# A change to a kernel

A Trainium2 kernel in raw Bass. Each change is traced through the code before it is run; then its result is given, and at the end why.

## The inputs

The reference program's inputs, by name, type and shape:

~~~text
x: float32 [4096, 256]
src: int32 [65536]
dst: int32 [65536]
edge_attr_16: float32 [65536, 16]
edge_weight: float32 [65536]
L0_gnn_vn_emb0: float32 [256]
L0_gnn_We: float32 [5, 16, 256]
L0_gnn_be: float32 [5, 256]
L0_gnn_W1: float32 [5, 256, 512]
L0_gnn_b1: float32 [5, 512]
L0_gnn_W2: float32 [5, 512, 256]
L0_gnn_b2: float32 [5, 256]
L0_gnn_bn_g: float32 [5, 256]
L0_gnn_bn_b: float32 [5, 256]
L0_gnn_bn_m: float32 [5, 256]
L0_gnn_bn_v: float32 [5, 256]
L0_gnn_Wv1: float32 [4, 256, 256]
L0_gnn_bv1: float32 [4, 256]
L0_gnn_vn_g: float32 [4, 256]
L0_gnn_vn_b: float32 [4, 256]
L0_gnn_vn_m: float32 [4, 256]
L0_gnn_vn_v: float32 [4, 256]
L0_gnn_Wv2: float32 [4, 256, 256]
L0_gnn_bv2: float32 [4, 256]
L1_gnn_W_rel: float32 [256, 256]
L1_gnn_b_rel: float32 [256]
L1_gnn_W_root: float32 [256, 256]
L1_gnn_gamma: float32 [256]
L1_gnn_beta: float32 [256]
L2_gnn_W: float32 [256, 256]
L2_gnn_att_src: float32 [8, 32]
L2_gnn_att_dst: float32 [8, 32]
L2_gnn_bias: float32 [256]
L3_gnn_W1: float32 [256, 256]
L3_gnn_b1: float32 [256]
L3_gnn_W2: float32 [256, 256]
L3_gnn_b2: float32 [256]
L3_gnn_W3: float32 [256, 256]
L3_gnn_b3: float32 [256]
~~~

## The kernel

This version passes the check below. Parts that the changes do not touch are left out, as marked.

~~~python
import numpy as np
import concourse.bass as bass
from concourse import mybir
from contextlib import ExitStack
F32 = mybir.dt.float32
I32 = mybir.dt.int32
ALU = mybir.AluOpType
ACT = mybir.ActivationFunctionType
AX = mybir.AxisListType
P = 128
N = 4096
D = 256
# ... lines 13 to 18 left out
NB = N // P
# ... lines 20 to 28 left out
GW = D + HEADS
AW = D + HEADS + 1
# ... lines 31 to 35 left out
def build(nc, x, src, dst, edge_attr, edge_weight, vn_emb0, We, be, W1, b1, W2, b2, bn_g, bn_b, bn_m, bn_v,
# ... lines 37 to 39 left out
    with ctx:
# ... lines 41 to 44 left out
        def sem(name):
            return ctx.enter_context(nc.semaphore(name))
        tables = [nc.dram_tensor(f"node_table{n}", [N, D], F32, kind="Internal").ap() for n in range(2)]
        node_table = tables[0]
# ... lines 49 to 51 left out
        H = sb("H", [P, NB * D])
        AGG = sb("AGG", [P, NB * AW])
        Y = sb("Y", [P, NB * D])
# ... lines 55 to 58 left out
        S = sb("S", [P, U, P])
# ... lines 60 to 87 left out
        tab = sb("tab", [P, 2, GW])
# ... lines 89 to 93 left out
        stats = sb("stats", [P, NB, 6])
        mv = sb("mv", [P, NB, 2])
        rstd = sb("rstd", [P, NB])
        eps = sb("eps", [P, 1])
# ... lines 98 to 115 left out
        run, last, pen = (stk_f[:, n * P:n * P + P] for n in (5, 6, 7))
# ... lines 117 to 146 left out
        runsT = sem("runsT")
        picks_ready = sem("picks_ready")
        t_in = sem("t_in")
        t_done = sem("t_done")
        t_copied = sem("t_copied")
# ... lines 152 to 157 stand in the diff
        tab_ready = sem("tab_ready")
        stored = [sem("stored0"), sem("stored1")]
        loads_seen = sem("loads_seen")
        a_made = sem("a_made")
        a_turned = sem("a_turned")
# ... lines 163 to 170 left out
        nd = nc.vector.alloc_register("units_dve")
        npe = nc.tensor.alloc_register("units_pe")
        na_dve, nb_dve = (nc.vector.alloc_register(f"n{c}_dve") for c in "ab")
        na_pe, nb_pe, nx_pe = (nc.tensor.alloc_register(f"n{c}_pe") for c in "abx")
        na_act = nc.scalar.alloc_register("na_act")
        lo_dve = [nc.vector.alloc_register(f"lo{q}_dve") for q in range(OB)]
# ... lines 177 to 184 stand in the diff
            return ap.rearrange("p a b -> p (a b)")
        def copied(o, i):
            return nc.vector.tensor_scalar(o, i, 1.0, None, ALU.mult)
        def row_bcast(ap):
            return ap.partition_broadcast(P)
        def span_of(eng, h):
            v = eng.value_load(span_row[0:1, bass.ds(2 * h, 1)], min_val=NB, max_val=NB * NB + NB - 1)
# ... lines 192 to 196 left out
        def units(eng, lo, cnt, unit):
            unit(lo, True)
            with eng.If(cnt > 1):
                with eng.Fori(1, cnt) as j:
                    unit(nc.s_assert_within(lo + j, 0, NB - 1,
                                            skip_runtime_bounds_check_because="lo + cnt <= NB") if lo is not None
                         else None, False)
        def one_hots(dve, h, blk, c, g):
            dve.wait_ge(onehot_used, c + 4 * g + 4)
            nc.vector.scalar_tensor_tensor(
                S[:, 4 * g:4 * g + 4, :], iota[:, :].unsqueeze(1).to_broadcast([P, 4, P]),
                block_start[:, bass.ds(blk, 1)],
                dst_f[:, bass.ds(U * h + 4 * g, 4)].unsqueeze(2).to_broadcast([P, 4, P]), ALU.add, ALU.is_equal
# ... lines 210 to 212 left out
        def next_indices(act, k, i, ob, scores=None):
# ... lines 214 to 217 left out
            nc.scalar.copy(idx[:, U * ob:U * ob + U],
                           src_i[:, bass.ds(nc.s_assert_within(
# ... lines 220 to 222 left out
        def gather_octet(pool, k, i, ob, table, gw, behind=0):
            pool.wait_ge(octet_free, NO * k + OB * i + 1 + ob + behind)
            pool.wait_ge(idx_ready, NO * k + OB * i + ob + 1)
            pool.sem_inc(idx_seen, 1)
            for q in range(U * ob, U * ob + U):
                nc.gpsimd.indirect_dma_start(
                    ring[:, q, 0:gw], None, table,
                    bass.IndirectOffsetOnAxis(ap=idx[:, q:q + 1], axis=0)).then_inc(gathered[q], 16)
        def gather_rows(pool, k, table, gw, behind=0):
            if k == 0:
                gather_octet(pool, 0, 0, OB - 1, table, gw)
            with pool.Fori(1 if k == 0 else 0, NG) as i:
                for ob in range(OB):
                    gather_octet(pool, k, i, ob, table, gw, behind)
        def edge_pass(kind, k, loads=None, first_work=None, first_dve=None, side=None):
            with nc.Block() as block:
                @block.sync
                def _(sp):
                    if loads:
# ... lines 242 to 248 stand in the diff
                        first_work[0](pe)
                    with pe.Fori(0, NG) as i:
                        for ob in range(OB):
                            h = OB * i + ob
                            cnt = pe.value_load(span_row[0:1, bass.ds(2 * h + 1, 1)], min_val=1, max_val=NB)
                            def unit(_, first):
# ... lines 255 to 269 left out
                                pe.reg_add(npe, npe, U)
# ... lines 271 to 275 left out
                def _(act):
                    if first_work:
                        first_work[1](act)
                    with act.Fori(0, NG) as i:
                        for ob in range(OB):
                            for q in range(U * ob, U * ob + U):
                                if kind == WEIGHTED:
                                    act.wait_ge(gathered[q], 16 * (NG * k + i + 1))
                                    nc.scalar.activation(ring[:, q, 0:D], ring[:, q, 0:D], ACT.Copy,
                                                         scale=weight[:, bass.ds(RING * i + q, 1)]
# ... lines 286 to 290 left out
                def _(dve):
                    nc.vector.memset(AGG[:, :], 0.0)
                    nc.vector.memset(psA[:, 0:D], 0.0)
                    dve.reg_mov(last_blk, 0)
# ... lines 295 to 299 left out
                    def add_sums():
                        b = nc.s_assert_within(dve.snap(last_blk), 0, NB - 1,
                                               skip_runtime_bounds_check_because="a unit's block")
                        a = AGG[:, bass.ds(b * AW, D)]
                        return nc.vector.tensor_tensor(a, a, psA[:, 0:D], ALU.add)
                    with dve.Fori(0, NG) as i:
                        for ob in range(OB):
                            h = OB * i + ob
                            lo, cnt = span_of(dve, h)
                            def unit(blk, first):
# ... lines 310 to 315 left out
                                dve.reg_mov(last_blk, blk)
                                dve.reg_add(nd, nd, U)
# ... lines 318 to 324 left out
        def message_pass(l, loads, loads_behind, first_work, w2, own_loads, next_be):
            Hc, Hn = (H, Y) if l % 2 == 0 else (Y, H)
            tmp = shared[:, 8 * D:9 * D]
            def block_of(t, b, pitch=D):
                return t[:, bass.ds(b * pitch, D)]
            def a_block(b):
                return nc.s_assert_within(b, 0, NB - 1, skip_runtime_bounds_check_because="a block of the octet")
            with nc.Block() as block:
                @block.sync
                def _(sp):
                    seen = loads(sp)
                    with sp.Fori(0, NG) as i:
                        for ob in range(OB):
                            o = NO * l + OB * i + ob
                            sp.wait_ge(encoded, U * (o + 1))
                            sp.dma_start(stk[:, ob, :], stack_table[bass.ds((OB * i + ob) * P, P), :]
# ... lines 341 to 344 left out
                def _(pool):
                    gather_rows(pool, l, tables[l % 2], D)
                @block.tensor
                def _(pe):
# ... lines 349 to 386 left out
                    with pe.Fori(0, NG) as i:
                        for ob in range(OB):
# ... lines 389 to 394 left out
                            cnt = pe.value_load(span_row[0:1, bass.ds(2 * h + 1, 1)], min_val=1, max_val=NB)
                            def unit(first):
# ... lines 397 to 407 left out
                                pe.reg_add(npe, npe, U)
                            unit(True)
                            with pe.If(cnt > 1):
                                with pe.Fori(1, cnt):
# ... lines 412 to 417 left out
                                    pe.reg_add(nf_pe, nf_pe, 1)
# ... lines 419 to 427 left out
                    for s in (f_turned, f_turned, f_hid, f_hid, f_result):
                        pe.sem_inc(s, 1)
                    pe.reg_add(nf_pe, nf_pe, 3)
                @block.scalar
                def _(act):
                    nc.scalar.copy(whole(AGG, D, AW), whole(Hc)).then_inc(sums_start, 1)
                    first_work[1](act)
                    for r in done_act:
                        act.reg_mov(r, 0)
                    def relu(n):
# ... lines 438 to 440 left out
                        for j in range(4):
                            ins = nc.scalar.activation(hT[:, 0, P * j:P * j + P], psO[:, P * j:P * j + P],
                                                       ACT.Relu, bias=b1_col[:, j:j + 1])
# ... lines 444 to 447 left out
                        nc.scalar.copy(tT[:, 0, :], psT[:, 0:D]).then_inc(f_copied, 1)
                    def move(n, b1, b2):
                        act.wait_ge(f_tab, n)
                        if next_be is not None:
                            act.dma_start(tables[(l + 1) % 2][bass.ds(b2 * P, P), :], tab[:, 0, 0:D]
# ... lines 453 to 458 stand in the diff
                            for q in range(U * ob, U * ob + U):
                                act.wait_ge(pre_added, NT * l + RING * i + q + U + 1)
                                nc.scalar.activation(ring[:, q, 0:D], ring[:, q, 0:D], ACT.Relu
                                                     ).then_inc(message, 1)
                            next_indices(act, l, i, ob)
                            with act.If(cnt > 1):
                                with act.Fori(1, cnt) as j:
                                    n = act.snap(nf_act)
# ... lines 467 to 472 stand in the diff
                    n = act.snap(nf_act)
# ... lines 474 to 488 stand in the diff
                    act.sem_inc(loads_seen, 1)
                @block.vector
                def _(dve):
                    nc.vector.memset(psA[:, 0:D], 0.0)
# ... lines 493 to 498 stand in the diff
                    def last():
                        return a_block(dve.snap(last_blk))
                    def add_sums():
                        a = block_of(AGG, last(), AW)
                        return nc.vector.tensor_tensor(a, a, psA[:, 0:D], ALU.add)
                    def scaled(n):
                        dve.wait_ge(f_result, n)
                        nc.vector.tensor_tensor(tmp, psV[:, 0:D], bias_row[:, :], ALU.add).then_inc(f_used, 1)
# ... lines 507 to 514 stand in the diff
                            dve.wait_ge(f_stored, n * 16)
                            nc.vector.tensor_tensor(tab[:, 0, 0:D], hn, next_be[:, :], ALU.add).then_inc(f_tab, 1)
                            nc.vector.tensor_tensor(hn, hn, vn[:, :], ALU.add)
                        else:
                            nc.vector.tensor_tensor(hn, tmp, block_of(Hc, b), ALU.add)
                            dve.drain()
# ... lines 521 to 527 stand in the diff
                            o = NO * l + h
                            lo, cnt = span_of(dve, h)
                            for u in range(U):
                                q = U * ob + u
                                dve.wait_ge(gathered[q], 16 * (NG * l + i + 1))
# ... lines 533 to 536 left out
                            def unit(blk):
# ... lines 538 to 543 left out
                                dve.reg_add(nd, nd, U)
                            unit(lo)
                            dve.reg_mov(last_blk, lo)
                            with dve.If(cnt > 1):
                                with dve.Fori(1, cnt) as j:
                                    n = dve.snap(nf_dve)
                                    b = a_block(lo + j)
                                    scaled(n)
# ... lines 552 to 558 stand in the diff
                                    dve.reg_add(nf_dve, nf_dve, 1)
                                    dve.drain()
                    c = dve.snap(nd)
                    n = dve.snap(nf_dve)
                    scaled(n)
                    dve.wait_ge(onehot_used, c + U)
                    dve.wait_ge(unit_added, c + U)
# ... lines 566 to 581 stand in the diff
            final = n == 2
            def block_of(t, b, pitch=D):
                return t[:, bass.ds(b * pitch, D)]
            def a_block(b):
                return nc.s_assert_within(b, 0, NB - 1, skip_runtime_bounds_check_because="a block of the octet")
            with nc.Block() as block:
# ... lines 588 to 592 left out
                def _(pool):
                    gather_rows(pool, k, tables[n % 2], D, 1)
                @block.tensor
                def _(pe):
# ... lines 597 to 610 left out
                    with pe.Fori(0, NG) as i:
                        for ob in range(OB):
                            h = OB * i + ob
                            cnt = pe.value_load(span_row[0:1, bass.ds(2 * h + 1, 1)], min_val=1, max_val=NB)
                            def unit(first):
# ... lines 616 to 629 left out
                                pe.reg_add(npe, npe, U)
                            unit(True)
                            with pe.If(cnt > 1):
                                with pe.Fori(1, cnt):
# ... lines 634 to 638 left out
                                    pe.reg_add(nf_pe, nf_pe, 1)
                    if not final:
# ... lines 641 to 644 left out
                        pe.sem_inc(f_turned, 1)
                        pe.sem_inc(f_result, 1)
                    pe.reg_add(nf_pe, nf_pe, 2)
                @block.scalar
                def _(act):
                    nc.scalar.copy(whole(AGG, D, AW), whole(Y)).then_inc(sums_start, 1)
                    act.reg_mov(done_act[0], 0)
                    act.reg_mov(done_act[1], 0)
                    def copy(m):
                        if final:
                            act.wait_ge(f_in, m)
                            nc.scalar.activation(rstd[:, 0:1], mv[:, 0, 1:2],
                                                 ACT.Sqrt, bias=eps[:, 0:1]).then_inc(f_copied, 1)
# ... lines 658 to 660 left out
                    def move(m, b):
                        act.wait_ge(f_tab, m)
                        act.dma_start((out if final else tables[(n + 1) % 2])[bass.ds(b * P, P), :], tab[:, 0, 0:D]
                                      ).then_inc(f_stored, 16)
                    with act.Fori(0, NG) as i:
                        for ob in range(OB):
                            lo, cnt = span_of(act, OB * i + ob)
                            next_indices(act, k, i, ob)
                            with act.If(cnt > 1):
                                with act.Fori(1, cnt) as j:
                                    m = act.snap(nf_act)
                                    copy(m)
                                    move(m, a_block(act.snap(done_act[0])))
                                    act.reg_mov(done_act[0], a_block(lo + j - 1))
                                    act.reg_add(nf_act, nf_act, 1)
                    m = act.snap(nf_act)
                    copy(m)
                    move(m, a_block(act.snap(done_act[0])))
                    if not final:
                        act.drain()
                        act.sem_inc(f_copied, 1)
                    move(m + 1, NB - 1)
                    act.reg_add(nf_act, nf_act, 2)
                    act.wait_ge(f_stored, act.snap(nf_act) * 16)
                    act.sem_inc(loads_seen, 1)
                @block.vector
                def _(dve):
                    nc.vector.memset(psA[:, 0:D], 0.0)
                    dve.reg_mov(last_blk, 0)
                    dve.reg_mov(done_dve[0], 0)
                    if final:
                        nc.vector.tensor_tensor(whole(H), whole(H), over(bias), ALU.add)
                    dve.drain()
                    dve.wait_ge(sums_start, L + n + 1)
                    def last():
                        return a_block(dve.snap(last_blk))
                    def dinv_of(b):
                        return dinv[:, bass.ds(b, 1)]
                    def add_sums():
                        a = block_of(AGG, last(), AW)
                        return nc.vector.tensor_tensor(a, a, psA[:, 0:D], ALU.add)
                    def put_in(m, b):
                        a = block_of(AGG, b, AW)
                        if final:
                            nc.vector.scalar_tensor_tensor(a, a, dinv_of(b), block_of(H, b), ALU.mult, ALU.add)
                            dve.drain()
                            nc.vector.bn_stats(stats[:, 0, :], a)
                            dve.drain()
                            nc.vector.bn_aggr(mv[:, 0, :], stats[:, 0, :]).then_inc(f_in, 1)
                        else:
                            dve.wait_ge(f_turned, m)
                            nc.vector.scalar_tensor_tensor(tin[:, 0, :], a, dinv_of(b), bias, ALU.mult, ALU.add
                                                           ).then_inc(f_in, 1)
                    def finish(m, b):
                        if final:
                            dve.wait_ge(f_copied, m)
                            nc.vector.reciprocal(rstd[:, 0:1], rstd[:, 0:1])
                            dve.drain()
                            dve.wait_ge(f_stored, m * 16)
                            nc.vector.tensor_scalar(tab[:, 0, 0:D], block_of(AGG, b, AW),
                                                    mv[:, 0, 0:1], rstd[:, 0:1],
                                                    ALU.subtract, ALU.mult).then_inc(f_tab, 1)
                        else:
                            dve.wait_ge(f_result, m)
                            nc.vector.tensor_scalar(block_of(Y, b), psO[:, 0:D], dinv_of(b), None, ALU.mult
                                                    ).then_inc(f_used, 1)
                            dve.drain()
                            dve.wait_ge(f_stored, m * 16)
                            copied(tab[:, 0, 0:D], block_of(Y, b)).then_inc(f_tab, 1)
                    with dve.Fori(0, NG) as i:
                        for ob in range(OB):
                            h = OB * i + ob
                            lo, cnt = span_of(dve, h)
                            def unit(blk):
# ... lines 735 to 740 left out
                                dve.reg_add(nd, nd, U)
                            unit(lo)
                            dve.reg_mov(last_blk, lo)
                            with dve.If(cnt > 1):
                                with dve.Fori(1, cnt) as j:
                                    m = dve.snap(nf_dve)
                                    b = a_block(lo + j)
                                    unit(b)
                                    dve.drain()
                                    finish(m, a_block(dve.snap(done_dve[0])))
                                    put_in(m, last())
                                    dve.reg_mov(done_dve[0], last_blk)
                                    dve.reg_mov(last_blk, b)
                                    dve.reg_add(nf_dve, nf_dve, 1)
# ... lines 755 to 766 left out
                    if not final:
                        dve.sem_inc(f_in, 1)
                    dve.reg_add(nf_dve, nf_dve, 2)
        def max_pass(k):
            with nc.Block() as block:
# ... lines 772 to 775 left out
                def _(sp):
                    with sp.Fori(0, NG) as i:
                        for ob in range(OB):
# ... lines 779 to 783 left out
                            sp.sem_inc(octet_free, 1)
                @block.tensor
                def _(pe):
                    with pe.Fori(0, NG) as i:
                        for g in range(GR):
# ... lines 789 to 795 left out
                            nc.tensor.transpose(psE[:, 1536:1536 + P], last[:, :], ident[:, :]).then_inc(runsT, 1)
# ... lines 797 to 824 left out
                def _(dve):
# ... lines 826 to 853 left out
                    with dve.Fori(0, 2 * NG if GR == 2 else NG) as n:
# ... lines 855 to 887 left out
                        nc.vector.tensor_tensor(run[:, :], run[:, :], last[:, :], ALU.mult).then_inc(runs_ready, 1)
# ... lines 889 to 907 left out
        def attend_pass(loads):
# ... lines 909 to 933 left out
            with nc.Block() as block:
# ... lines 935 to 1042 left out
                def _(dve):
# ... lines 1044 to 1074 left out
                    def exponents(i, ob):
# ... lines 1076 to 1087 left out
                        nc.vector.tensor_tensor(al[:, :, :], al[:, :, :], found[:, :, HEADS:2 * HEADS],
                                                ALU.subtract).then_inc(logits, 1)
# ... lines 1090 to 1094 left out
                    with dve.Fori(0, NG) as i:
                        for ob in range(OB):
                            h = OB * i + ob
                            dve.wait_ge(exps, h + 1)
                            for u in range(U):
                                q = U * ob + u
                                hv = ring[:, q, 0:D].rearrange("p (h c) -> p h c", h=HEADS)
                                nc.vector.tensor_tensor(
                                    hv, hv, ring[:, q, D:GW].unsqueeze(2).to_broadcast([P, HEADS, C]),
                                    ALU.mult).then_inc(weighed, 1)
# ... lines 1105 to 1110 left out
                            dve.reg_add(nb_dve, nb_dve, U)
                            def again(j, second):
# ... lines 1113 to 1117 left out
                                dve.reg_mov(last_blk, b)
                                dve.reg_add(nb_dve, nb_dve, U)
# ... lines 1120 to 1143 left out
        def node_phase(m, pre, post, store=None, st=0, pool_post=None, weights=wa_sb, width=D, act_table=None,
# ... lines 1145 to 1151 left out
            with nc.Block() as block:
                @block.sync
                def _(sp):
# ... lines 1155 to 1157 left out
                    if store:
# ... lines 1159 to 1161 left out
                        sp.sem_inc(loads_seen, 1)
# ... lines 1163 to 1171 left out
                def _(dve):
                    def before(b, q, hb):
# ... lines 1174 to 1180 left out
                    staged(dve, before, rest, after)
# ... lines 1182 to 1236 left out
        def blk(t, b, w=D, pitch=D):
            return t[:, bass.ds(b * pitch, w)] if not isinstance(b, int) else t[:, b * pitch:b * pitch + w]
# ... lines 1239 to 1254 left out
        node_view = node_table.rearrange("(b p) f -> p b f", p=P)
        dst_in, src_in, features_in, weight_in = sem("dst_in"), sem("src_in"), sem("features_in"), sem("weight_in")
        x_in, first_rows = [sem(f"x_in{c}") for c in range(4)], sem("first_rows")
        scratch = flat(w1_sb[:, :, :])
        iota_t = scratch[:, 0:P].bitcast(I32)
        start_t = scratch[:, P:P + NB].bitcast(I32)
        with nc.Block() as block:
# ... lines 1262 to 1275 left out
            def _(pe):
                pe.reg_mov(npe, 0)
                pe.sem_inc(octet_free, OB - 1)
                pe.sem_inc(rows_used, OB)
                pe.sem_inc(onehot_used, U)
                pe.sem_inc(encoded, OB * U)
                pe.sem_inc(unit_added, U)
                pe.sem_inc(pre_added, U)
                pe.sem_inc(scoresT, GR)
                for s in (a_turned, a_copied, a_found, b_used, b_used, b_added):
                    pe.sem_inc(s, U)
                pe.sem_inc(stored[0], 16)
                pe.sem_inc(stored[1], 16)
                for s in (t_in, t_done, t_copied, o_done, o_used):
                    pe.sem_inc(s, 2)
# ... lines 1291 to 1296 stand in the diff
                act.reg_mov(nf_act, 1)
                act.dma_start(vn[:, :], row_bcast(vn_emb0)).then_inc(first_rows, 16)
                act.dma_start(be_row[:, :], row_bcast(be[0])).then_inc(first_rows, 16)
                for c in range(4):
                    act.dma_start(whole(H)[:, 8 * c:8 * c + 8, :],
                                  x.rearrange("(b p) f -> p b f", p=P)[:, 8 * c:8 * c + 8, :]).then_inc(x_in[c], 16)
            @block.vector
            def _(dve):
                dve.reg_mov(nd, 0)
                dve.reg_mov(nf_dve, 1)
                for t in (psO, psV):
                    nc.vector.memset(t[:, :], 0.0)
# ... lines 1309 to 1314 stand in the diff
        blk_t = scratch[:, 2 * P:2 * P + NT].bitcast(I32)
        pairs_t = flat(w2_odd[:, :, :])
        on_vector([
            lambda: nc.vector.tensor_copy(iota[:, :], iota_t),
            lambda: nc.vector.tensor_copy(block_start[:, :], start_t),
# ... lines 1320 to 1348 left out
        on_vector([
# ... lines 1350 to 1359 left out
            lambda: nc.vector.tensor_scalar(mixed, last_of, -1.0, NB - 1.0, ALU.mult, ALU.add),
            lambda: nc.vector.scalar_tensor_tensor(last_of, mixed, flag, last_of, ALU.mult, ALU.add),
            lambda: nc.vector.scalar_tensor_tensor(mixed, first_of, flag, first_of, ALU.mult, ALU.subtract),
            lambda: nc.vector.tensor_tensor(last_of, last_of, mixed, ALU.add),
            lambda: nc.vector.tensor_scalar_add(last_of, last_of, 1.0),
            lambda: nc.vector.scalar_tensor_tensor(mixed, last_of, float(NB), mixed, ALU.mult, ALU.subtract),
# ... lines 1366 to 1399 left out
        def load_we(sp, l):
# ... lines 1401 to 1405 left out
            sp.sem_inc(loads_seen, 1)
        def at(t, l):
            return t[bass.ds(l, 1)].squeeze(0) if not isinstance(l, int) else t[l]
# ... lines 1409 to 1435 left out
        with nc.Block() as block:
            @block.gpsimd
            def _(pool):
                pool.wait_ge(first_table, 16 * 4)
                for ob in range(OB - 1):
                    gather_octet(pool, 0, 0, ob, node_table, D)
            @block.vector
            def _(dve):
# ... lines 1444 to 1448 left out
                for c in range(4):
                    dve.wait_ge(x_in[c], 16)
                    nc.vector.tensor_tensor(blocks(Y, c), blocks(H, c), over(be_row[:, :], 8), ALU.add
                                            ).then_inc(table_made, 1)
                dve.wait_ge(features_in, 16)
                for hp in range(NO // 2):
                    if hp % 8 == 4:
                        nc.vector.tensor_tensor(blocks(H, hp // 8), blocks(H, hp // 8), over(vn[:, :], 8), ALU.add)
# ... lines 1457 to 1466 left out
                    then(nc.vector.tensor_tensor(mid, ea, hb, ALU.subtract))
                    then(nc.vector.tensor_copy(mb, mid))
                    then(nc.vector.tensor_tensor(lo3, mid, mb, ALU.subtract))
# ... lines 1470 to 1505 left out
            def _(sp):
# ... lines 1507 to 1510 left out
                for c in range(4):
                    sp.wait_ge(table_made, c + 1)
                    sp.dma_start(node_view[:, 8 * c:8 * c + 8, :], whole(Y)[:, 8 * c:8 * c + 8, :]
# ... lines 1514 to 1520 left out
                sp.sem_inc(loads_seen, 1)
# ... lines 1522 to 1525 left out
        def layer(l, last_layer):
# ... lines 1527 to 1529 left out
            def loads(sp):
                for o, i in copies:
                    sp.dma_start(o, i).then_inc(layer_loaded, 16)
                def seen(sp):
                    sp.wait_ge(layer_loaded, 16 * len(copies) * (l + 1))
                    sp.sem_inc(loads_seen, 1)
                return seen
            def first_pe(pe):
                if not last_layer:
                    now = H if l % 2 == 0 else Y
# ... lines 1540 to 1556 left out
                pe.sem_inc(parts_seen, 1)
            def first_act(act):
                act.wait_ge(early_loaded, 16 * 7 * (l + 1))
                ins = nc.scalar.activation(rows[:, 0, :], rows[:, 0, :], ACT.Sqrt, bias=eps[:, 0:1])
                if not last_layer:
                    act.wait_ge(virtual_loaded, 16 * 8 * (l + 1))
                    ins = nc.scalar.activation(vrows[:, 0, :], vrows[:, 0, :], ACT.Sqrt, bias=eps[:, 0:1])
                ins.then_inc(roots, 1)
            def first_dve(dve):
# ... lines 1566 to 1571 left out
                chain(lambda: nc.vector.tensor_copy(ab, we_rep[:, :]),
                      lambda: nc.vector.tensor_tensor(b_, we_rep[:, :], ab, ALU.subtract),
                      lambda: nc.vector.tensor_copy(bb, b_),
                      lambda: nc.vector.tensor_tensor(c, b_, bb, ALU.subtract),
                      lambda: nc.vector.tensor_scalar(a, ab, wpart[:, 0:1], None, ALU.mult),
                      lambda: nc.vector.scalar_tensor_tensor(a, bb, wpart[:, 1:2], a, ALU.mult, ALU.add))
                nc.vector.scalar_tensor_tensor(we_stk[:, :], c, wpart[:, 2:3], a, ALU.mult, ALU.add
                                               ).then_inc(we_split, 1)
                dve.wait_ge(roots, l + 1)
                chain(lambda: nc.vector.reciprocal(rows[:, 0, :], rows[:, 0, :]),
                      lambda: nc.vector.tensor_tensor(scale_row[:, :], rows[:, 0, :], rows[:, 1, :], ALU.mult),
                      lambda: nc.vector.tensor_tensor(bias_row[:, :], rows[:, 4, :], rows[:, 2, :], ALU.subtract),
                      lambda: nc.vector.tensor_tensor(bias_row[:, :], bias_row[:, :], scale_row[:, :], ALU.mult),
                      lambda: nc.vector.tensor_tensor(bias_row[:, :], bias_row[:, :], rows[:, 3, :], ALU.add),
                      lambda: nc.vector.tensor_tensor(w2[:, :, :], w2[:, :, :], over(scale_row[:, :], 4), ALU.mult))
                if last_layer:
                    return
                chain(lambda: nc.vector.reciprocal(vrows[:, 0, :], vrows[:, 0, :]),
                      lambda: nc.vector.tensor_tensor(scale_row[:, :], vrows[:, 0, :], vrows[:, 1, :], ALU.mult),
                      lambda: nc.vector.tensor_tensor(vrows[:, 2, :], vrows[:, 4, :], vrows[:, 2, :], ALU.subtract),
                      lambda: nc.vector.tensor_tensor(vrows[:, 2, :], vrows[:, 2, :], scale_row[:, :], ALU.mult),
# ... lines 1593 to 1596 left out
                nc.vector.tensor_scalar(vtT, psT[:, 0:D], 1.0, None, ALU.mult).then_inc(vn_dve, 1)
                dve.wait_ge(vn_pe, VPE * l + 3)
                chain(lambda: nc.vector.tensor_tensor(vtin, psO[:, 0:D], scale_row[:, :], ALU.mult),
# ... lines 1600 to 1602 left out
                nc.vector.tensor_scalar(vtT, psT[:, 0:D], 1.0, None, ALU.mult).then_inc(vn_dve, 1)
# ... lines 1604 to 1607 left out
                dve.sem_inc(firsts_done, 1)
# ... lines 1609 to 1611 left out
        def block_stats(b):
            return nc.vector.bn_stats(flat(stats[:, :, :])[:, bass.ds(b * 6, 6)] if not isinstance(b, int)
                                      else stats[:, b, :], blk(AGG, b, D, AW))
        def node_rows(b):
            return node_table[bass.ds(b * P, P), :] if not isinstance(b, int) else node_table[b * P:b * P + P, :]
# ... lines 1617 to 1623 left out
        def layer_norm(store=None, t=AGG, pitch=AW):
            n = norms[0]
            norms[0] += 1
            half = NB // 2
            with nc.Block() as block:
                @block.vector
                def _(dve):
                    for b in range(NB):
                        ins = nc.vector.bn_aggr(mv[:, b, :], stats[:, b, :])
                    dve.drain().then_inc(aggregated, 1)
                    dve.wait_ge(root_ready, n + 1)
                    nc.vector.reciprocal(rstd[:, :], rstd[:, :])
                    dve.drain()
                    nc.vector.scalar_tensor_tensor(shift[:, :], mv[:, :, 0:1].rearrange("p b o -> p (b o)"), -1.0,
                                                   rstd[:, :], ALU.mult, ALU.mult)
                    dve.drain().then_inc(norm_ready, 1)
                    for b in range(0, NB, 2):
                        nc.vector.tensor_scalar(H[:, D * b:D * b + D], t[:, pitch * b:pitch * b + D],
                                                mv[:, b, 0:1], rstd[:, b:b + 1], ALU.subtract, ALU.mult
                                                ).then_inc(norm_done, 1)
                @block.scalar
                def _(act):
                    act.wait_ge(aggregated, n + 1)
                    nc.scalar.activation(rstd[:, :], mv[:, :, 1:2].rearrange("p b o -> p (b o)"),
                                         ACT.Sqrt, bias=eps[:, 0:1]).then_inc(root_ready, 1)
                    act.wait_ge(norm_ready, n + 1)
                    for b in range(1, NB, 2):
                        nc.scalar.activation(H[:, D * b:D * b + D], t[:, pitch * b:pitch * b + D], ACT.Identity,
                                             bias=shift[:, b:b + 1], scale=rstd[:, b:b + 1]
                                             ).then_inc(norm_done_act, 1)
                @block.sync
                def _(sp):
                    if store:
                        for c in range(4):
                            sp.wait_ge(norm_done, half * n + half // 4 * (c + 1))
                            sp.wait_ge(norm_done_act, half * n + half // 4 * (c + 1))
                            b = NB // 4 * c
                            sp.dma_start(store[:, b:b + NB // 4, :], whole(H)[:, b:b + NB // 4, :]
                                         ).then_inc(norm_stored, 16)
                        norms_stored[0] += 4 * 16
                        sp.wait_ge(norm_stored, norms_stored[0])
        norm_done_act = sem("norm_done_act")
        norms_stored = [0]
        def on_both(*steps, stats_too=False):
            cut = 21
            with nc.Block() as block:
# ... lines 1670 to 1681 left out
                def _(pool):
                    for step in steps:
                        step(nc.gpsimd, cut, NB)
                        pool.drain()
                    pool.sem_inc(pool_rows, 1)
# ... lines 1687 to 1693 stand in the diff
        att_rows = tT2[:, :, :]
        weights_in, weights_turned, weights_copied = sem("weights_in"), sem("weights_turned"), sem("weights_copied")
        root_in, root_turned, root_copied = sem("root_in"), sem("root_turned"), sem("root_copied")
        root_done, root_used = sem("root_done"), sem("root_used")
        attention_in = sem("attention_in")
# ... lines 1699 to 1726 left out
        def pair(t, i):
            return t[:, bass.ds(nc.s_assert_within(i & (NG - 1), 0, NG - 1,
                                                   skip_runtime_bounds_check_because="the low bits") * (2 * D), 2 * D)]
        def root_start(act):
            for t in (root_copied, root_done, root_used):
                act.sem_inc(t, 1)
            nc.scalar.copy(flat(tin[:, :, :]), H[:, 0:2 * D]).then_inc(root_in, 1)
# ... lines 1734 to 1751 left out
        def root_act(act, i, ob):
            if ob == 1:
                act.wait_ge(root_turned, i + 1)
                act.wait_ge(root_done, i + 1)
                nc.scalar.copy(flat(tT[:, :, :]), psT[:, 0:2 * D]).then_inc(root_copied, 1)
            if ob == 3:
                nc.scalar.copy(flat(tin[:, :, :]), pair(H, i + 1)).then_inc(root_in, 1)
        def root_dve(dve, i, ob):
            if ob == 3:
                dve.wait_ge(root_done, i + 2)
                nc.vector.tensor_tensor(pair(Y, i).rearrange("p (b f) -> p b f", f=D),
# ... lines 1763 to 1767 left out
        def pre_second(dve, b, q):
            return copied(tin[:, q, :], blk(AGG, b, D, AW))
        def to_agg(dve, b, q):
            return nc.vector.tensor_tensor(blk(AGG, b, D, AW), result_of(q), blk(Y, b), ALU.add)
# ... lines 1772 to 1777 left out
        on_vector([lambda: nc.vector.tensor_scalar(scale_row[:, :], psA[:, 0:D], 1.0 / N, None, ALU.mult)])
# ... lines 1779 to 1781 left out
        with nc.Block() as block:
            @block.vector
            def _(dve):
                for g in dve_groups:
                    r = sums(GRP * g, GRP * g + GRP)
                    nc.vector.tensor_tensor(r, r, over(scale_row[:, :], GRP), ALU.subtract).then_inc(squares_dve, 1)
                prod = tin2[:, :, :]
                for r, scores in ((0, D), (1, D + HEADS)):
                    nc.vector.tensor_tensor(prod, hT[:, :, 0:D], att_rows[:, r:r + 1, :].to_broadcast([P, 2, D]),
                                            ALU.mult)
# ... lines 1792 to 1797 left out
            def _(pool):
                for g in pool_groups:
                    r = sums(GRP * g, GRP * g + GRP)
                    nc.gpsimd.tensor_tensor(r, r, over(scale_row[:, :], GRP), ALU.subtract).then_inc(squares_pool, 1)
            @block.scalar
            def _(act):
                for g in range(NB // GRP):
# ... lines 1805 to 1808 left out
                    nc.scalar.activation(rows_of(Y, GRP * g, GRP * g + GRP), sums(GRP * g, GRP * g + GRP), ACT.Square
                                         ).then_inc(squared, 1)
            @block.tensor
            def _(pe):
                for b in range(NB):
                    if b % GRP == 0:
                        pe.wait_ge(squared, b // GRP + 1)
                    nc.tensor.matmul(psV[:, 0:D], ones[:, :], Y[:, D * b:D * b + D],
                                     start=(b == 0), stop=(b == NB - 1))
        on_scalar([lambda: nc.scalar.activation(scale_row[:, :], psV[:, 0:D], ACT.Sqrt, bias=eps[:, 0:1],
                                                scale=1.0 / N)])
        on_vector([lambda: nc.vector.reciprocal(scale_row[:, :], scale_row[:, :]),
                   lambda: nc.vector.tensor_tensor(scale_row[:, :], scale_row[:, :], rows[:, 0, :], ALU.mult)])
        def relu(e, b0, b1):
            return e.tensor_scalar(sums(b0, b1), sums(b0, b1), 0.0, None, ALU.max)
        def add_h(e, b0, b1):
            return e.tensor_tensor(sums(b0, b1), sums(b0, b1), rows_of(H, b0, b1), ALU.add)
        def relu_add(e, b0, b1):
            if e is nc.vector:
                return e.scalar_tensor_tensor(sums(b0, b1), sums(b0, b1), 0.0, rows_of(H, b0, b1), ALU.max, ALU.add)
# ... lines 1829 to 1831 left out
        on_both(lambda e, b0, b1: e.tensor_tensor(sums(b0, b1), sums(b0, b1), over(scale_row[:, :], b1 - b0),
                                                  ALU.mult),
                lambda e, b0, b1: e.tensor_tensor(sums(b0, b1), sums(b0, b1), over(rows[:, 1, :], b1 - b0), ALU.add),
                relu_add, relu_add, stats_too=True)
        layer_norm()
        def pre_h(dve, b, q):
            return copied(tin[:, q, :], blk(H, b))
        def post_att(dve, b, q):
            r = result_of(q, GW + HEADS)
            for n, scores in enumerate((a_src, a_dst)):
                nc.vector.tensor_copy(blk(flat(scores[:, :, :]), b, HEADS, HEADS),
                                      r[:, D + HEADS * n:D + HEADS * n + HEADS])
            return copied(tab[:, q, :], r[:, 0:GW])
        def table_att(act, b, q):
            return nc.scalar.copy(blk(Y, b), tab[:, q, 0:D])
        def store_att(sp, b, q):
            t = att_table[bass.ds(b * P, P), :] if not isinstance(b, int) else att_table[b * P:b * P + P, :]
            return sp.dma_start(t, tab[:, q, :])
# ... lines 1850 to 1852 left out
        aS, aD, aM, eS = (flat(t[:, :, :]) for t in (a_src, a_dst, a_max, ex_self))
        both = stk_f[:, 8 * P:8 * P + NB * 2 * HEADS].rearrange("p (b h) -> p b h", b=NB)
        W2 = 2 * HEADS
        on_vector([
            lambda: nc.vector.tensor_tensor(aM, aM, aD, ALU.add),
            lambda: nc.vector.scalar_tensor_tensor(aM, aM, 0.2, aM, ALU.mult, ALU.max),
# ... lines 1859 to 1861 left out
            lambda: nc.vector.tensor_tensor(both, both, tgt[:, :, 0:W2], ALU.subtract),
            lambda: nc.vector.tensor_copy(tgt[:, :, W2:2 * W2], both),
            lambda: nc.vector.tensor_tensor(both, both, tgt[:, :, W2:2 * W2], ALU.subtract),
            lambda: nc.vector.tensor_copy(tgt[:, :, 2 * W2:3 * W2], both),
            lambda: nc.vector.tensor_tensor(eS, aS, aD, ALU.add),
            lambda: nc.vector.scalar_tensor_tensor(eS, eS, 0.2, eS, ALU.mult, ALU.max),
            lambda: nc.vector.tensor_tensor(eS, eS, aM, ALU.subtract),
# ... lines 1869 to 1929 left out
~~~

## The check

Each version is built for the chip and then run in the instruction-level simulator with its race detector on. The run must end, and the outputs must be finite and agree with the reference within bounds. A version can fail by a data race, a semaphore race, a deadlock, NaN or inf, wrong values, a read of memory that it has not written, or a refusal by the build. The simulator fills memory that was never written with NaN and refuses most reads of bytes that still belong to an earlier tile. The race detector takes semaphore waits and drains, with what follows from them, as order. Queue order serves between TensorE's matmuls and transposes, except in the row-tile case below; on another engine it does not order a compute instruction's write after an earlier compute instruction's read, whatever the distance. It also counts as data races, when nothing orders them, two engines on one PSUM bank and 32-partition quadrant, reads included; two matmuls from different row tiles of one tiling mode into one bank and quadrant; and two Pool instructions in which different Q7 cores both read or both write the same 16 partitions, the cores being counted from each operand's start partition. A wait on an engine's compute instruction covers its earlier compute instructions. Most reads of SBUF or PSUM bytes last written under another tensor's name are refused, padding included.

## Change 1, to the kernel above

~~~diff
--- before.py
+++ after.py
@@ -152,6 +152,7 @@
         f_in, f_turned, f_copied, f_hid = sem("f_in"), sem("f_turned"), sem("f_copied"), sem("f_hid")
         f_relu, f_result, f_used = sem("f_relu"), sem("f_result"), sem("f_used")
         f_tab, f_stored = sem("f_tab"), sem("f_stored")
+        n_in, n_root, n_tab, n_stored = sem("n_in"), sem("n_root"), sem("n_tab"), sem("n_stored")
         sums_start = sem("sums_start")
         o_done = sem("o_done")
         o_used = sem("o_used")
@@ -177,8 +178,9 @@
         cnt_dve = [nc.vector.alloc_register(f"cnt{q}_dve") for q in range(OB)]
         cnt_pe = [nc.tensor.alloc_register(f"cnt{q}_pe") for q in range(OB)]
         last_blk = nc.vector.alloc_register("last_block")
-        done_dve = [nc.vector.alloc_register(f"done{n}_dve") for n in range(2)]
-        done_act = [nc.scalar.alloc_register(f"done{n}_act") for n in range(2)]
+        done_dve = [nc.vector.alloc_register(f"done{n}_dve") for n in range(3)]
+        done_act = [nc.scalar.alloc_register(f"done{n}_act") for n in range(3)]
+        nn_dve, nn_act = (e.alloc_register("nn") for e in (nc.vector, nc.scalar))
         nf_dve, nf_pe, nf_act = (e.alloc_register("nf") for e in (nc.vector, nc.tensor, nc.scalar))
         nf16_dve, nf16_act = (e.alloc_register("nf16") for e in (nc.vector, nc.scalar))
         def flat(ap):
@@ -242,7 +244,7 @@
                         loads(sp)
                 @block.gpsimd
                 def _(pool):
-                    gather_rows(pool, k, node_table, D)
+                    gather_rows(pool, k, tables[1], D)
                 @block.tensor
                 def _(pe):
                     if first_work:
@@ -453,6 +455,17 @@
                                           ).then_inc(f_stored, 16)
                         else:
                             act.dma_start(tab[:, 0, 0:D], x[bass.ds(b1 * P, P), :]).then_inc(f_stored, 16)
+                    def norm_step(b):
+                        if next_be is None:
+                            k = act.snap(nn_act)
+                            act.wait_ge(n_tab, k)
+                            act.dma_start(tables[(l + 1) % 2][bass.ds(b * P, P), :], tab[:, 1, 0:D]
+                                          ).then_inc(n_stored, 16)
+                            act.wait_ge(n_in, k)
+                            nc.scalar.activation(rstd[:, 0:1], mv[:, 0, 1:2], ACT.Sqrt, bias=eps[:, 0:1]
+                                                 ).then_inc(n_root, 1)
+                            act.reg_add(nn_act, nn_act, 1)
+                    act.reg_mov(nn_act, 1)
                     with act.Fori(0, NG) as i:
                         for ob in range(OB):
                             lo, cnt = span_of(act, OB * i + ob)
@@ -467,6 +480,8 @@
                                     relu(n)
                                     copy(n)
                                     move(n, a_block(act.snap(done_act[0])), a_block(act.snap(done_act[1])))
+                                    norm_step(a_block(act.snap(done_act[2])))
+                                    act.reg_mov(done_act[2], done_act[1])
                                     act.reg_mov(done_act[1], done_act[0])
                                     act.reg_mov(done_act[0], a_block(lo + j - 1))
                                     act.reg_add(nf_act, nf_act, 1)
@@ -474,15 +489,23 @@
                     relu(n)
                     copy(n)
                     move(n, a_block(act.snap(done_act[0])), a_block(act.snap(done_act[1])))
+                    norm_step(a_block(act.snap(done_act[2])))
                     relu(n + 1)
                     act.drain()
                     act.sem_inc(f_copied, 2)
                     move(n + 1, NB - 1, a_block(act.snap(done_act[0])))
+                    norm_step(a_block(act.snap(done_act[1])))
                     if next_be is not None:
                         move(n + 2, None, NB - 1)
                     else:
                         act.wait_ge(f_stored, (n + 2) * 16)
                         act.sem_inc(f_stored, 16)
+                        norm_step(a_block(act.snap(done_act[0])))
+                        act.wait_ge(n_tab, act.snap(nn_act))
+                        act.dma_start(tables[(l + 1) % 2][(NB - 1) * P:NB * P, :], tab[:, 1, 0:D]
+                                      ).then_inc(n_stored, 16)
+                        act.wait_ge(n_stored, act.snap(nn_act) * 16 + 16)
+                        act.sem_inc(loads_seen, 1)
                     act.sem_inc(f_relu, 2)
                     act.reg_add(nf_act, nf_act, 3)
                     act.wait_ge(f_stored, act.snap(nf_act) * 16)
@@ -493,6 +516,7 @@
                     dve.reg_mov(last_blk, 0)
                     for r in done_dve:
                         dve.reg_mov(r, 0)
+                    dve.reg_mov(nn_dve, 1)
                     dve.drain()
                     first_work[2](dve)
                     dve.wait_ge(sums_start, l + 1)
@@ -507,8 +531,21 @@
                     def put_in(n, b):
                         dve.wait_ge(f_turned, n)
                         copied(tin[:, 0, :], block_of(AGG, b, AW)).then_inc(f_in, 1)
-                    def finish(n, b):
+                    def normalise(b):
+                        k = dve.snap(nn_dve)
                         hn = block_of(Hn, b)
+                        dve.wait_ge(n_root, k)
+                        nc.vector.reciprocal(rstd[:, 0:1], rstd[:, 0:1])
+                        dve.drain()
+                        nc.vector.tensor_scalar(hn, hn, mv[:, 0, 0:1], rstd[:, 0:1], ALU.subtract, ALU.mult)
+                        dve.drain()
+                        dve.wait_ge(n_stored, k * 16)
+                        copied(tab[:, 1, 0:D], hn).then_inc(n_tab, 1)
+                        dve.reg_add(nn_dve, nn_dve, 1)
+                    def finish(n, b, before):
+                        hn = block_of(Hn, b)
+                        if next_be is None:
+                            normalise(before)
                         if next_be is not None:
                             nc.vector.scalar_tensor_tensor(hn, tmp, 0.0, block_of(Hc, b), ALU.max, ALU.add)
                             dve.drain()
@@ -521,7 +558,9 @@
                             dve.wait_ge(f_stored, n * 16)
                             nc.vector.tensor_tensor(hn, hn, tab[:, 0, 0:D], ALU.add).then_inc(f_tab, 1)
                             dve.drain()
-                            nc.vector.bn_stats(flat(stats[:, :, :])[:, bass.ds(b * 6, 6)], hn)
+                            nc.vector.bn_stats(stats[:, 0, :], hn)
+                            dve.drain()
+                            nc.vector.bn_aggr(mv[:, 0, :], stats[:, 0, :]).then_inc(n_in, 1)
                     with dve.Fori(0, NG) as i:
                         for ob in range(OB):
                             h = OB * i + ob
@@ -552,7 +591,8 @@
                                     unit(b)
                                     dve.drain()
                                     put_in(n, last())
-                                    finish(n, a_block(dve.snap(done_dve[1])))
+                                    finish(n, a_block(dve.snap(done_dve[1])), a_block(dve.snap(done_dve[2])))
+                                    dve.reg_mov(done_dve[2], done_dve[1])
                                     dve.reg_mov(done_dve[1], done_dve[0])
                                     dve.reg_mov(done_dve[0], last_blk)
                                     dve.reg_mov(last_blk, b)
@@ -566,16 +606,19 @@
                     add_sums()
                     dve.drain()
                     put_in(n, last())
-                    finish(n, a_block(dve.snap(done_dve[1])))
+                    finish(n, a_block(dve.snap(done_dve[1])), a_block(dve.snap(done_dve[2])))
                     dve.drain()
                     scaled(n + 1)
                     dve.drain()
-                    finish(n + 1, a_block(dve.snap(done_dve[0])))
+                    finish(n + 1, a_block(dve.snap(done_dve[0])), a_block(dve.snap(done_dve[1])))
                     dve.drain()
                     scaled(n + 2)
                     dve.drain()
-                    finish(n + 2, last())
+                    finish(n + 2, last(), a_block(dve.snap(done_dve[0])))
                     dve.drain()
+                    if next_be is None:
+                        normalise(last())
+                        dve.drain()
                     dve.sem_inc(f_in, 2)
                     dve.reg_add(nf_dve, nf_dve, 3)
         def conv_pass(n, k, bias, w, loads=None):
@@ -1291,6 +1334,8 @@
                 for s in (f_turned, f_copied, f_result, f_hid):
                     pe.sem_inc(s, 1)
                 pe.sem_inc(f_stored, 16)
+                pe.sem_inc(n_root, 1)
+                pe.sem_inc(n_stored, 16)
                 pe.reg_mov(nf_pe, 1)
             @block.scalar
             def _(act):
@@ -1309,6 +1354,8 @@
                 nc.vector.memset(hT[:, :, :], 0.0)
                 nc.vector.memset(ones[:, :], 1.0)
                 nc.vector.memset(eps[:, :], EPS)
+                nc.vector.memset(rstd[:, :], 1.0)
+                nc.vector.memset(mv[:, :, :], 1.0)
                 nc.vector.memset(ring[:, :, AW - 1:RW], 1.0)
                 dve.wait_ge(dst_in, 16)
                 nc.vector.tensor_copy(dst_f[:, :], dst_i[:, :])
@@ -1687,7 +1734,7 @@
             both_count[0] += 1
         pool_rows = sem("pool_rows")
         both_count = [0]
-        layer_norm(node_view, Y, D)
+        H, Y = Y, H
         def col_w(w):
             return w.rearrange("(f p) n -> p f n", p=P)
         wg = hT[:, :, 0:GW + HEADS]
~~~

### Trace

**Step 1. The hunks.**
- 152: new semaphores n_in, n_root, n_tab, n_stored.
- 177: a third done register on DVE and ACT, plus nn_dve and nn_act.
- 242: the edge pass gathers from `tables[1]`.
- 453 to 489 (ACT): `norm_step` stores `tab[:, 1, 0:D]` and takes the root of `mv[:, 0, 1:2]` into `rstd[:, 0:1]`. It is called in each trip and in the tail; the tail adds a last store and a loads_seen increment.
- 493 to 606 (DVE): `normalise`, called at the head of `finish` in the last layer; `bn_aggr` now runs per block; done registers shift; a tail call.
- 1291, 1309: n_root seeded 1 and n_stored 16; rstd and mv set to 1.0.
- 1687: `layer_norm(node_view, Y, D)` becomes `H, Y = Y, H`.

**Step 2. Which block is normalised?** There are 31 trips for NB = 32.
- DVE trip 1: done = (0,0,0), last = 0. `finish(n, 0, 0)` is a dummy. Afterwards done = (0,0,0), last = 1.
- Trip 2: `finish(0, before 0)`, dummy. Afterwards done0 = 1, last = 2.
- Trip 3: `finish` makes the real block 0, before = 0. Afterwards done1 = 1, done0 = 2, done2 = 0.
- Trip 4: `finish(1, before 0)` normalises real block 0 with the stats made in trip 3.
- Trip 17: `finish(14, before 13)`.
- After 31 trips: last = 31, done = (30, 29, 28). The tail calls are (29,28), (30,29), (31,30), then `normalise(31)`.

Every block is normalised once after its real value. The dummies on block 0 are overwritten by `tensor_tensor(hn, tmp, block_of(Hc, b), ALU.add)`, which takes nothing from hn. ACT's done_act gets `lo + j - 1`, so it holds 30, 29, 28 likewise. Its tail stores 28, 29, 30 and NB - 1.

**Step 3. Do the counts meet?** `normalise` runs 31 + 3 + 1 = 35 times, so n_tab reaches 35. `norm_step` runs 34 times and nn_act ends at 35; the closing `act.wait_ge(n_tab, act.snap(nn_act))` needs 35. n_stored totals 16 + 35·16 = 576, and the wait is 35·16 + 16 = 576. n_root reaches 1 + 34 = 35, and the last `normalise` waits for 35. n_in gets 31 + 3 = 34 before that call, as many as ACT waits for. All agree.

**Step 4. Can the two engines block each other?** At k = 1 DVE passes on the seeds n_root = 1 and n_stored = 16, increments n_tab to 1, then runs the sum, whose tab read needs f_stored, and increments n_in to 1. ACT's `move` waits f_tab, then `norm_step` waits n_tab 1, stores, waits n_in 1 and raises n_root to 2. DVE at k = 2 waits for exactly that. In the tail, n_root 34 comes from `norm_step(done_act[1])`, which stands before ACT's `act.wait_ge(f_stored, (n + 2) * 16)`. No cycle appears.

**Step 5. Are mv, rstd, tab[:, 1] and the table rows ordered?** ACT's root reads mv and writes rstd after n_in k. The increment sits on `bn_aggr`, later than DVE's uses of rstd in `normalise` k. DVE touches rstd again only after n_root k + 1, and rewrites mv only after that wait too. `dve.wait_ge(n_stored, k * 16)` precedes the rewriting of tab[:, 1], so the previous store has landed. As DMA k follows n_tab k, repeated stores to block 0's rows are ordered as well. First contents: the memsets write rstd and mv; the Hn rows are finite if earlier layers filled that buffer.

**Step 6. Are the bytes of hn ordered inside DVE?** `normalise(before)` does:
- `tensor_scalar(hn, hn, mv..., rstd...)`, then `dve.drain()`;
- `dve.wait_ge(n_stored, k * 16)`;
- `copied(tab[:, 1, 0:D], hn).then_inc(n_tab, 1)`, a read of hn;
- `dve.reg_add(nn_dve, nn_dve, 1)`.

Back in `finish` with next_be None, the next engine instruction is `nc.vector.tensor_tensor(hn, tmp, block_of(Hc, b), ALU.add)`, a write of hn. From step 2, in trips 1, 2 and 3 before and b are both 0, so these are the same 256 columns of Hn. Between read and write stand only a register add and Python branches. The drain in `finish` comes after the write, as does `dve.wait_ge(f_stored, n * 16)`. The n_tab increment is waited on by ACT, and nothing returns from it to DVE before the write.

The check says that queue order on an engine other than TensorE does not order a compute instruction's write after an earlier compute instruction's read. The Trainium skill's VectorE page describes the per-op DRAIN as a start-to-start gap and not as a visibility fence, so that does not close it.

**Step 7. Does older code of the same look refute this?** The other branch reads hn into tab and then runs `tensor_tensor(hn, hn, vn...)`; the final conv reads AGG and then updates `a` from `a`. Those writers read the same bytes themselves. The writer here does not: it is a plain overwrite. Elsewhere in this pass a drain or wait separates such pairs, as `dve.drain()` at the end of each trip. The older lines lower certainty but do not supply an order.

**Step 8. The remaining places.** The swap happens when building, after the layers; later functions see the normalised buffer as H. For `tables[(l + 1) % 2]` to be `tables[1]`, the last l must be even; the lines giving L are left out. No wait on loads_seen is printed. Operands are SBUF on DVE and ACT, which is legal. ACT's final n_stored wait covers the stores.

**Step 9. Forecast.** Indices, counts and cross-engine handshakes close. The one gap is the read of Hn block 0 by the copy into tab[:, 1] against the overwrite right behind it, in the first trip of the last layer and again in the next two. It does not depend on the schedule. A data race on SBUF is the expected first failure; the doubt is how the detector treats the similar in-place pairs.

Verdict before the run: it fails with a data race (chance of passing: 24 in 100).

### Result

The version failed with a data race.

~~~text
RaceCondition: Single-core race (core 0)
WRITE(Y) without proper synchronization with prior op READ(Y) which is DVE instruction #4482, but this WRITE is only synchronized with DVE instructions through #4481.
Prior Instruction I-13908 : DVE TensorScalarPtr wait:S[n_stored]>=R[DVE_tmp_13905] out=[dt.float32@tab_set+264:[[528, 128], [1, 256]]] in=[dt.float32@Y_set:R[DVE_tmp_13901][[8192, 128], [1, 256]], 1] op0=AluOpType.mult reverse0=False op1=AluOpType.bypass reverse1=False apply_transpose=False is_tensor_scalar_addr=False is_scalar_tensor_tensor=False is_tensor_tensor_scan=False negate_second_output=False  update:S[n_tab]++1
Current Instruction I-13910 : DVE TensorTensor out=[dt.float32@Y_set:R[DVE_tmp_13917][[8192, 128], [1, 256]]] in=[dt.float32@shared_set+2048:[[3072, 128], [1, 256]], dt.float32@H_set:R[DVE_tmp_13915][[8192, 128], [1, 256]]] op=AluOpType.add 
~~~

## Trying a fix

Step 6 found it: prior READ(Y), I-13908, is the `n_tab` copy in `normalise`; current WRITE(Y), I-13910, is `finish`'s overwrite. #4482 belongs to the read, while DVE order reaches only #4481. A drain between them must cover the copy; the tail's own call already has one.

~~~diff
--- before.py
+++ after.py
@@ -547,4 +547,5 @@
                         if next_be is None:
                             normalise(before)
+                            dve.drain()
                         if next_be is not None:
                             nc.vector.scalar_tensor_tensor(hn, tmp, 0.0, block_of(Hc, b), ALU.max, ALU.add)
~~~

The drain puts the copy's read of `hn` before the sum's write, in every trip and in the three tail calls. It waits on no semaphore and changes no count, so the handshakes stay as they were. The message's write to Y beside an H input also shows that the last l is even, hence `tables[1]`. What remains is a fault hidden by this one, in left-out readers of the swapped buffers or of the node table. Chance of passing: 83 in 100.

The patched version passed the check.

The run confirms that the drain orders the pair in the simulator; the version was not run on a chip. The patch cures the fault and keeps the whole change. One drain serves every call of `finish` in the last layer, though by step 2's recount the blocks coincide in trips 1 to 3. From trip 4 on, and in the three tail calls, the copy and the sum are on different blocks, so there the drain orders more than this pair needs.

## Why change 1 failed

The deciding rule is the check's: on an engine other than TensorE, queue order does not order a compute instruction's write after an earlier compute instruction's read, whatever the distance.

Before the change, the last layer's `finish` read `hn` last in `bn_stats`, and the `dve.drain()` at the end of the trip stood before the next overwrite. The change put a new reader behind that drain.

Chip harm is unclear. The Trainium skill's VectorE page says that its automatic DRAIN does not make a same-engine read-after-write safe, and measures stale reads there. That measurement is not of a write after a read.

The trace in hindsight. Steps 2 and 6 decided it and hold: the first gives the coincidence of blocks, the second the missing order. Recounting gives 31 + 3 + 1 = 35 calls of `normalise`, 34 of `norm_step` and n_stored 16 + 35·16 = 576, as written.

Step 7's reason for sparing the older pairs, that their writers read the same bytes themselves, remains a guess; no run isolates it. The 31 trips of step 2 assume spans that chain across octets, whose making is only partly printed.

Step 8's open parity is settled: the message has Y as Hn, so l is even and the store goes to `tables[1]`. The patched version's pass supports, in the simulator, the counts and handshakes closed in steps 3 to 5.

To carry over. When a pipelined step is put in front of another on VectorE, evaluate both block registers in every trip, the dummy warm-up trips included: if they name the same block, a trailing read needs a drain, or a wait that covers it, before the next step's overwrite.
